# A change to a kernel

A Trainium2 kernel in Tile for eight cores. Each change is traced through the code before it is run; then its result is given, and at the end why.

## The inputs

From the reference program:

~~~python
kernel_name = 'mk_prb_d1_jaxref_r4_431418'
~~~

The reference program's inputs, by name, type and shape, before any split over the cores:

~~~text
L0_attn_hidden_states: bfloat16 [8, 512, 512]
L0_attn_w_q: bfloat16 [512, 512]
L0_attn_w_kv: bfloat16 [64, 512]
L0_attn_w_proj: bfloat16 [512, 512]
L0_attn_b_proj: bfloat16 [512]
L0_ffn_gate_w: bfloat16 [32, 512]
L0_ffn_gate_bias: bfloat16 [32]
L0_ffn_fc1_w: bfloat16 [256, 512]
L0_ffn_fc2_w: bfloat16 [512, 256]
L0_ffn_w1: bfloat16 [32, 256, 256]
L0_ffn_w2: bfloat16 [32, 256, 256]
L0_ffn_shared_up_w: bfloat16 [1024, 512]
L0_ffn_shared_down_w: bfloat16 [512, 1024]
~~~

## The kernel

This version passes the check below.

~~~python
import numpy as np
import ml_dtypes
import concourse.tile as tile
import concourse.bass as bass
from concourse import mybir
from concourse.dve_ops import TENSOR_MUL_SAT, TENSOR_TENSOR_REDUCE_ADD_MIN
from concourse.libnrt import (PhysicalAddress, get_dma_mask_from_physical,
                              logical_to_physical_core_id)
F32 = mybir.dt.float32
BF = mybir.dt.bfloat16
FP16 = mybir.dt.float16
U16 = mybir.dt.uint16
U32 = mybir.dt.uint32
I32 = mybir.dt.int32
AF = mybir.ActivationFunctionType
ALU = mybir.AluOpType
AX = mybir.AxisListType
NBF = ml_dtypes.bfloat16
def input_shard_spec():
    return {"L0_attn_hidden_states": (("core_a", "core_b", "hbm"), None, None)}
def _tables():
    d = 32
    inv = 1.0 / 10000.0 ** (np.arange(0, d, 2, dtype=np.float32) / d)
    t = np.arange(512, dtype=np.float32)
    fr = np.einsum("i,j->ij", t, inv)
    fr = np.concatenate([fr, fr], -1)
    sb = (np.arange(0, d, 2, dtype=np.float32) + 0.4 * d) / (1.4 * d)
    pw = (t - 256) / 128
    sc = sb[None, :] ** pw[:, None]
    sc = np.concatenate([sc, sc], -1)
    sgn = np.concatenate([-np.ones(16), np.ones(16)])[None, :]
    cq, sq = np.cos(fr) * sc, np.sin(fr) * sc * sgn
    ck, sk = np.cos(fr) / sc / 32, np.sin(fr) / sc / 32 * sgn
    tb = np.stack([cq, sq, ck, sk], 1)
    return np.ascontiguousarray(
        tb.reshape(4, 128, 4, 32).transpose(1, 0, 2, 3)).astype(np.float32)
def kernel(tc, ins, outs):
    nc = tc.nc
    x = ins["L0_attn_hidden_states"][0]
    W = {k[3:]: v for k, v in ins.items()}
    of = outs[0].rearrange("b s f -> (b s) f")
    E = mybir.EngineType
    p_ = np.arange(128)
    cb = np.zeros((128, 768), np.float32)
    cb[:, 0:128] = np.eye(128)
    cb[:, 128:256] = p_[:, None] < p_[None, :]
    cb[:, 640:768] = np.triu(np.full((128, 128), -1e30), 1)
    ch = np.zeros((128, 184), np.float16)
    ch[:, 0:16] = np.arange(16)
    ch[:, 16:48] = np.arange(32) - 32
    ch[:, 48:176] = (p_[:, None] % 16 == p_[None, :] % 16)
    ch[:, 176:184] = (p_[:, None] // 16 == np.arange(8)[None, :])
    tb_ = _tables().reshape(128, 512).astype(NBF)
    c16_d = nc.inline_tensor(np.concatenate([cb.astype(NBF).view(np.uint16), tb_.view(np.uint16),
                                             ch.view(np.uint16)], 1), "c16_c")
    cf = np.zeros((128, 4 + 512), np.float32)
    cf[:, 0:4] = p_[:, None] + 128 * np.arange(4)[None, :]
    cf[:, 4:] = _tables().reshape(128, 512)
    cf_d = nc.inline_tensor(cf, "cf_c")
    with tc.sbuf_pool(name="s", bufs=1) as sp, tc.psum_pool(name="pa", bufs=1) as pa:
        def T(shape, dt, name, bufs=1, tag=None):
            return sp.tile(shape, dt, name=name, bufs=bufs, tag=tag or name)
        def PS(name, shape=(128, 512), dt=F32, tag="mm", bufs=None, pool=pa):
            bufs = bufs or {"mm": 2}.get(tag, 1)
            return pool.tile(list(shape), dt, name=name, tag=tag, bufs=bufs)
        man = tc.manual_schedule(engines={E.PE, E.Activation, E.DVE, E.SP, E.Pool})
        man.__enter__()
        def tload(dst, src):
            return nc.sync.dma_start_transpose(out=dst, in_=src)
        def loadT(name, src, cols, **kw):
            t = T([128, cols // 128, src.shape[0]], BF, name, **kw)
            tload(t[:], src)
            return t
        xs = T([128, 4, 512], BF, "xs")
        for b in range(4):
            (nc.sync if b < 2 else nc.scalar).dma_start(out=xs[:, b, :], in_=x[b * 128:(b + 1) * 128, :])
        gT = loadT("gT", W["ffn_gate_w"][:, :], 512)
        xT = loadT("xT", x, 512, tag="b4")
        cct = T([128, 1464], U16, "cct")
        nc.sync.dma_start(out=cct[:], in_=c16_d[:, :])
        cbt = cct[:, 0:768].bitcast(BF)
        tabh = cct[:, 768:1280].bitcast(BF).rearrange("p (b k d) -> p b k d", b=4, k=4)
        cht = cct[:, 1280:1464].bitcast(FP16)
        idn, tri = cbt[:, 0:128], cbt[:, 128:256]
        gbias = T([128, 32], BF, "gbias")
        nc.scalar.dma_start(out=gbias[:],
                            in_=W["ffn_gate_bias"].rearrange("(o e) -> o e", o=1).broadcast_to([128, 32]))
        ones = T([128, 128], BF, "ones")
        nc.vector.memset(ones[:], 1.0)
        warm = T([128, 1], F32, "warm")
        nc.vector.memset(warm[:], 1.0)
        epst = T([128, 2], F32, "epst")
        nc.vector.memset(epst[:, 0:1], 1e-5)
        nc.vector.memset(epst[:, 1:2], 1e-30)
        nc.scalar.preload_act_table_set("natural_log_exp_and_others")
        wkvT = loadT("wkvT", W["attn_w_kv"][:, :], 512)
        cft = T([128, 516], F32, "cft")
        nc.sync.dma_start(out=cft[:], in_=cf_d[:, :])
        tab = cft[:, 4:516].rearrange("p (b k d) -> p b k d", b=4, k=4)
        wqT = loadT("wqT", W["attn_w_q"][:, :], 512)
        fc1T = loadT("fc1T", W["ffn_fc1_w"][:, :], 512)
        upT = loadT("upT", W["ffn_shared_up_w"][:, :], 512)
        w1f = W["ffn_w1"].rearrange("e i l -> (e i) l")
        w2f = W["ffn_w2"].rearrange("e l i -> (e l) i")
        w1T = [[T([128, 2, 1024], BF, f"w1T{g}{i}") for i in range(2)] for g in range(4)]
        w2T = [[T([128, 2, 1024], BF, f"w2T{g}{i}") for i in range(2)] for g in range(4)]
        downT = T([128, 8, 512], BF, "downT", 1, "upT")
        projT = T([128, 4, 512], BF, "projT")
        fc2T = T([128, 2, 512], BF, "fc2T", 1, "fc1T")
        bpr = T([128, 512], BF, "bpr")
        def wload():
            for g in range(4):
                for i in range(2):
                    r0 = g * 2048 + i * 1024
                    yield tload(w1T[g][i][:], w1f[r0:r0 + 1024, :])
                    yield tload(w2T[g][i][:], w2f[r0:r0 + 1024, :])
                if g == 1:
                    yield nc.sync.dma_start(out=bpr[0:1, :], in_=W["attn_b_proj"].rearrange("(o e) -> o e", o=1))
                    yield tload(downT[:, 0:4, :], W["ffn_shared_down_w"][:, 0:512])
                    yield tload(downT[:, 4:8, :], W["ffn_shared_down_w"][:, 512:1024])
            yield tload(projT[:], W["attn_w_proj"][:, :])
            yield tload(fc2T[:], W["ffn_fc2_w"][:, :])
        wl = wload()
        def wnext(n):
            for _ in range(n):
                next(wl, None)
        wnext(3)
        gsc = T([128, 4, 8], F32, "gsc")
        nc.gpsimd.memset(gsc[:], -1e30)
        g2 = T([128, 4, 8], F32, "g2")
        nc.gpsimd.memset(g2[:], 3e38)
        idx = T([128, 136], U16, "idx")
        nc.gpsimd.memset(idx[:, 128:136], 0)
        idw = T([128, 40], U16, "idw")
        nc.gpsimd.memset(idw[:, 32:40], 0)
        sw = T([128, 2, 4, 128], BF, "sw")
        nc.gpsimd.memset(sw[:], 0.0)
        swT = T([128, 512, 2], BF, "swT")
        cidx = T([128, 4, 40], U16, "cidx")
        nc.gpsimd.memset(cidx[:], 0)
        vaug = T([128, 4, 33], BF, "vaug")
        nc.gpsimd.memset(vaug[:, :, 32:33], 1.0)
        nc.gpsimd.memset(bpr[:], 0.0)
        yg = [T([128, 516, 2], BF, f"yg{g}") for g in range(4)]
        for g in range(4):
            nc.gpsimd.memset(yg[g][:], 0.0)
        st = T([128, 4, 6], F32, "st")
        mv = T([128, 4, 2], F32, "mv")
        rs = T([128, 4], F32, "rs")
        xn = T([128, 4, 512], BF, "xn", 1, "xnon")
        xnT = T([128, 4, 512], BF, "xnT")
        for b in range(4):
            nc.vector.bn_stats(out=st[:, b, :], in_=xs[:, b, :])
            nc.vector.bn_aggr(out=mv[:, b, :], in_=st[:, b, :])
        nc.scalar.activation(rs[:], mv[:, :, 1], AF.Ln, bias=epst[:, 0:1])
        nc.scalar.activation(rs[:], rs[:], AF.Exp, scale=-0.5)
        pb1_cm = tc.psum_pool(name="pb1", bufs=1)
        pb1 = pb1_cm.__enter__()
        GA = lambda name, shape, dt=F32: PS(name, shape, dt, tag="ga", bufs=2, pool=pb1)
        pg = GA("pg", (128, 5, 32))
        for c in range(4):
            nc.tensor.matmul(pg[:, 4, :], lhsT=ones[:], rhs=gT[:, c, :], start=(c == 0), stop=False,
                             skip_group_check=True)
        for b in range(4):
            for c in range(4):
                nc.tensor.matmul(pg[:, b, :], lhsT=xT[:, c, b * 128:(b + 1) * 128], rhs=gT[:, c, :],
                                 start=False, stop=(b == 3 and c == 3), skip_group_check=True)
        bce = lambda ap: ap.unsqueeze(2).broadcast_to([128, 4, 32])
        lg = T([128, 4, 32], F32, "lg")
        gs = T([128, 32], F32, "gs")
        tmp = T([128, 4, 32], F32, "tmpg")
        sg = T([128, 4, 32], F32, "sg")
        def normv(b):
            nc.vector.tensor_scalar(xn[:, b, :], xs[:, b, :], mv[:, b, 0:1], rs[:, b:b + 1],
                                    op0=ALU.subtract, op1=ALU.mult)
        def norm(b):
            if b < 2:
                normv(b)
            pt = PS(f"xt{b}", (128, 4, 128), BF, tag="q", bufs=2, pool=pb1)
            for c in range(4):
                nc.tensor.transpose(pt[:, c, :], xn[:, b, c * 128:(c + 1) * 128], idn)
            return pt
        xt = {}
        for b in range(2):
            xt[b] = norm(b)
        for b in (2, 3):
            normv(b)
        nc.vector.tensor_copy(gs[:], pg[:, 4, :])
        nc.vector.tensor_tensor(tmp[:], gs[:].unsqueeze(1).broadcast_to([128, 4, 32]), bce(mv[:, :, 0]), ALU.mult)
        nc.vector.tensor_tensor(lg[:], pg[:, 0:4, :], tmp[:], ALU.subtract)
        nc.vector.tensor_tensor(lg[:], lg[:], bce(rs[:]), ALU.mult)
        nc.scalar.activation(sg[:], lg[:], AF.Exp, scale=-1.0)
        for b in range(4):
            if b > 1:
                xt[b] = norm(b)
            nc.scalar.copy(xnT[:, :, b * 128:(b + 1) * 128], xt[b][:])
        nc.vector.tensor_scalar(sg[:], sg[:], 1.0, None, op0=ALU.add)
        nc.vector.reciprocal(sg[:], sg[:])
        sb = T([128, 4, 32], F32, "sb")
        nc.vector.tensor_tensor(sb[:], sg[:], gbias[:].unsqueeze(1).broadcast_to([128, 4, 32]), ALU.add)
        hs = T([128, 8, 512], BF, "hs")
        def up(i, tag):
            p = PS(f"up{i}", tag=tag, pool=pa if tag != "pp" else psp)
            for c in range(4):
                nc.tensor.matmul(p[:], lhsT=upT[:, c, i * 128:(i + 1) * 128], rhs=xnT[:, c, :],
                                 start=(c == 0), stop=(c == 3))
            nc.scalar.activation(hs[:, i, :], p[:], AF.Relu)
        def sq(i, dve):
            if dve:
                nc.vector.tensor_tensor(hs[:, i, :], hs[:, i, :], hs[:, i, :], ALU.mult)
            else:
                nc.scalar.activation(hs[:, i, :], hs[:, i, :], AF.Square)
        pk = PS("pk", (128, 4, 64), tag="mm")
        for b in range(4):
            for c in range(4):
                nc.tensor.matmul(pk[:, b, :], lhsT=xnT[:, c, b * 128:(b + 1) * 128], rhs=wkvT[:, c, :],
                                 start=(b == 0 and c == 0), stop=(b == 3 and c == 3), skip_group_check=True)
        kf = T([128, 4, 32], F32, "kf")
        nc.scalar.copy(kf[:], pk[:, :, 0:32])
        nc.scalar.copy(vaug[:, :, 0:32], pk[:, :, 32:64])
        pq, qf = {}, {}
        def qproj(b):
            pq[b] = PS(f"pq{b}", tag="q", pool=pb1, bufs=2)
            for c in range(4):
                nc.tensor.matmul(pq[b][:], lhsT=xnT[:, c, b * 128:(b + 1) * 128], rhs=wqT[:, c, :],
                                 start=(c == 0), stop=(c == 3))
            tag = "pb" if b in (0, 3) else "pT"
            qf[b] = T([128, 16, 32], BF if b < 3 else F32, f"qf{b}", {"pb": 2, "pT": 3}[tag], tag)
            nc.scalar.copy(qf[b][:].rearrange("p h d -> p (h d)"), pq[b][:])
        qproj(0)
        t8 = T([128, 16, 8], F32, "t8")
        for i in range(16):
            nc.vector.max(t8[:, i, :], sb[:, i // 4, (i % 4) * 8:(i % 4) * 8 + 8])
        t8v = t8[:].rearrange("p (b g) k -> p b g k", b=4)
        nc.vector.tensor_tensor(gsc[:, :, 0:4], t8v[:, :, :, 0], t8v[:, :, :, 1], ALU.add)
        g8 = T([128, 4, 8], F32, "g8")
        for b in range(4):
            nc.vector.max(g8[:, b, :], gsc[:, b, :])
        nc.vector.tensor_copy(g2[:, :, 0:2], g8[:, :, 0:2])
        gm = T([128, 4, 8], F32, "gm")
        for b in range(4):
            nc.vector.match_replace(gm[:, b, :], g2[:, b, :], gsc[:, b, :], -2e30)
        sel = T([128, 4, 4], BF, "sel")
        nc.vector.tensor_scalar(sel[:], gm[:, :, 0:4], -2e30, None, op0=ALU.is_equal)
        pr = GA("pr", (128, 5, 4))
        nc.tensor.matmul(pr[:, 0:4, :], lhsT=tri, rhs=sel[:], start=True, stop=False, skip_group_check=True)
        for b in range(3):
            nc.tensor.matmul(pr[:, b + 1:4, :], lhsT=ones[:],
                             rhs=sel[:, b:b + 1, :].broadcast_to([128, 3 - b, 4]),
                             start=False, stop=False, skip_group_check=True)
        for b in range(4):
            nc.tensor.matmul(pr[:, 4, :], lhsT=ones[:], rhs=sel[:, b, :], start=False, stop=(b == 3),
                             skip_group_check=True)
        qproj(3)
        xlp = T([128, 512, 2], BF, "xlp")
        def xlat(l):
            p = PS(f"xl{l}", tag=f"y{l}")
            for c in range(4):
                nc.tensor.matmul(p[:], lhsT=fc1T[:, c, l * 128:(l + 1) * 128], rhs=xnT[:, c, :],
                                 start=(c == 0), stop=(c == 3))
            nc.scalar.copy(xlp[:, :, l], p[:])
        xlat(0)
        qkT = T([128, 4, 5, 128], BF, "qkT")
        qk = [T([128, 640], BF, f"qk{b}") for b in range(4)]
        k1 = T([128, 2, 4, 32], F32, "k1", 3, "h")
        pl = nc.gpsimd
        pl.tensor_tensor(k1[:, 0], kf[:], tab[:, :, 2, :], ALU.mult)
        pl.tensor_tensor(k1[:, 1, :, 0:16], kf[:, :, 16:32], tab[:, :, 3, 0:16], ALU.mult)
        pl.tensor_tensor(k1[:, 1, :, 16:32], kf[:, :, 0:16], tab[:, :, 3, 16:32], ALU.mult)
        for b in range(4):
            pl.tensor_tensor(qk[b][:, 512:640].rearrange("p (j d) -> p j d", j=4),
                             k1[:, 0, b:b + 1, :].broadcast_to([128, 4, 32]),
                             k1[:, 1, b:b + 1, :].broadcast_to([128, 4, 32]), ALU.add)
        def rotary_ops(b, eng):
            dt, tb = (BF, tabh) if b < 3 else (F32, tab)
            q1 = T([128, 16, 32], dt, f"q1{b}", 3, "t")
            q2 = T([128, 16, 32], dt, f"q2{b}", 3, "h")
            pv = qf[b]
            bc = lambda k, lo, hi: tb[:, b, k, lo:hi].unsqueeze(1).broadcast_to([128, 16, hi - lo])
            yield eng.tensor_tensor(q1[:], pv[:], bc(0, 0, 32), ALU.mult)
            yield eng.tensor_tensor(q2[:, :, 0:16], pv[:, :, 16:32], bc(1, 0, 16), ALU.mult)
            yield eng.tensor_tensor(q2[:, :, 16:32], pv[:, :, 0:16], bc(1, 16, 32), ALU.mult)
            yield eng.tensor_tensor(qk[b][:, 0:512].rearrange("p (h d) -> p h d", d=32), q1[:], q2[:], ALU.add)
        def rotary(b, eng):
            for _ in rotary_ops(b, eng):
                pass
        def flip(b):
            tload(qkT[:, b], qk[b][:])
        rotary(3, nc.gpsimd)
        regs, shp, py, hh = {}, {}, {}, {}
        def load_counts():
            for en in (E.PE, E.Activation, E.DVE):
                _, regs[en] = nc.values_load_multi_w_load_instructions(
                    cnti[0:1, 0:4], engines=[en], min_val=1, max_val=512,
                    skip_runtime_bounds_check_because="counts of 512 tokens, at least 1")
            for g in range(4):
                n_pe, n_act, n_dve = regs[E.PE][g], regs[E.Activation][g], regs[E.DVE][g]
                sp1, sp2 = nc.tensor.shape_register(2 * g), nc.tensor.shape_register(2 * g + 1)
                nc.tensor.move_shape([sp1, sp2], [[(1, n_pe)], [(2, n_pe)]])
                sa1, sa2, sa3 = (nc.scalar.shape_register(3 * g + i) for i in range(3))
                nc.scalar.move_shape([sa1, sa2, sa3], [[(1, n_act), (512, 2)], [(1, n_act)], [(2, n_act)]])
                sv = (nc.vector.shape_register(2 * g), nc.vector.shape_register(2 * g + 1))
                nc.vector.move_shape(list(sv), [[(1, n_dve)], [(2, n_dve)]])
                shp[g] = (sp1, sp2, sa1, sa2, sa3, sv)
        msb = T([128, 4, 32], F32, "msb")
        gneg = T([128, 4, 4], F32, "gneg")
        v = T([128, 4, 4], F32, "v")
        m8 = T([128, 4, 8], F32, "m8")
        p16 = T([128, 4, 4], F32, "p16")
        c16 = T([128, 4, 4], F32, "c16")
        mk = T([128, 4, 32], F32, "mk")
        cw = T([128, 4, 32], F32, "cw")
        ws = T([128, 4], F32, "ws")
        b16 = T([128, 16, 32], FP16, "b16", 6, "swb")
        a16 = T([128, 16, 16], FP16, "a16")
        a16r = T([128, 16, 8, 16], FP16, "a16r", 3, "pT")
        nc.vector.tensor_scalar(gneg[:], gm[:, :, 0:4], -2e30, -1e30, op0=ALU.not_equal, op1=ALU.mult)
        nc.vector.tensor_tensor(msb[:].rearrange("p b (g k) -> p b g k", g=4),
                                sb[:].rearrange("p b (g k) -> p b g k", g=4),
                                gneg[:].unsqueeze(3).broadcast_to([128, 4, 4, 8]), ALU.add)
        for b in range(4):
            nc.vector.max(m8[:, b, :], msb[:, b, :])
        nc.vector.scalar_tensor_tensor(v[:], pr[:, 0:4, :], -512.0, sel[:], op0=ALU.add, op1=ALU.mult)
        for b in range(4):
            nc.vector.match_replace(mk[:, b, :], m8[:, b, :], msb[:, b, :], -2e30)
        nc.vector.tensor_scalar(p16[:], v[:], 0.0625, -0.46875, op0=ALU.mult, op1=ALU.add)
        nc.vector.scalar_tensor_tensor(cw[:], mk[:], -2e30, sg[:], op0=ALU.is_equal, op1=ALU.mult)
        nc.vector.tensor_scalar(c16[:], p16[:], 12582912.0, -12582912.0, op0=ALU.add, op1=ALU.add)
        nc.vector.tensor_reduce(ws[:], cw[:], axis=AX.X, op=ALU.add)
        nc.vector.scalar_tensor_tensor(p16[:], c16[:], -16.0, v[:], op0=ALU.mult, op1=ALU.add)
        nc.vector.reciprocal(ws[:], ws[:])
        nc.vector.tensor_tensor(a16[:], cht[:, 0:16].unsqueeze(1).broadcast_to([128, 16, 16]),
                                p16[:].rearrange("p b g -> p (b g)").unsqueeze(2).broadcast_to([128, 16, 16]),
                                ALU.is_equal)
        nc.vector.scalar_tensor_tensor(cw[:], cw[:], 2.5, bce(ws[:]), op0=ALU.mult, op1=ALU.mult)
        nc.scalar.activation(cw[:], cw[:], AF.Ln, bias=epst[:, 1:2])
        for l in range(2):
            nc.scalar.activation(sw[:, l].rearrange("p b (g z) -> p b g z", g=4)[:, :, :, 0:4],
                                 cw[:].rearrange("p b (g a l) -> p b g a l", g=4, l=2)[:, :, :, :, l], AF.Exp, scale=0.5)
        xlat(1)
        qproj(1)
        nc.vector.tensor_tensor(a16[:].rearrange("p (b g) m -> p b (g m)", b=4),
                                a16[:].rearrange("p (b g) m -> p b (g m)", b=4),
                                cft[:, 0:4].unsqueeze(2).broadcast_to([128, 4, 64]), ALU.mult)
        nc.vector.tensor_tensor(b16[:], cht[:, 16:48].unsqueeze(1).broadcast_to([128, 16, 32]),
                                c16[:].rearrange("p b g -> p (b g)").unsqueeze(2).broadcast_to([128, 16, 32]),
                                ALU.is_equal)
        for i in (0, 8):
            nc.vector.tensor_copy(a16r[:, i:i + 8],
                                  a16[:, i:i + 8, :].unsqueeze(2).broadcast_to([128, 8, 8, 16]))
        cnti = T([128, 4], I32, "cnti")
        nc.vector.tensor_scalar(cnti[:], pr[:, 4, :], 1.0, None, op0=ALU.max)
        xpos = T([128, 4, 4, 8], FP16, "xpos")
        nc.vector.tensor_tensor(xpos[:].rearrange("p g b j -> p b g j"),
                                cht[:, 176:184].unsqueeze(1).unsqueeze(1).broadcast_to([128, 4, 4, 8]),
                                v[:].unsqueeze(3).broadcast_to([128, 4, 4, 8]), ALU.mult)
        pw = [PS(f"pw{l}", (128, 4, 128), BF, tag="mm") for l in range(2)]
        for l in range(2):
            for b in range(4):
                nc.tensor.transpose(pw[l][:, b, :], sw[:, l, b, :], idn)
            (nc.vector.tensor_copy, nc.scalar.copy)[l](swT[:, :, l], pw[l][:].rearrange("p b t -> p (b t)"))
        pi = GA("pi", (128, 128))
        for b in range(4):
            for g in range(4):
                nc.tensor.matmul(pi[:, g * 32:(g + 1) * 32],
                                 lhsT=a16r[:, b * 4 + g].rearrange("p a b -> p (a b)"),
                                 rhs=b16[:, b * 4 + g, :], start=(b == 0 and g == 0), stop=(b == 3 and g == 3),
                                 skip_group_check=True)
        qproj(2)
        r0 = rotary_ops(0, nc.vector)
        next(r0)
        next(r0)
        for g in range(4):
            nc.vector.tensor_copy(idw[32 * g:32 * g + 32, 0:32], pi[32 * g:32 * g + 32, g * 32:(g + 1) * 32])
        nc.vector.tensor_copy(idx[:, 0:128], pi[:])
        for _ in r0:
            pass
        flip(0)
        wnext(1)
        load_counts()
        pc = GA("pc", (128, 128))
        nc.tensor.matmul(pc[:], lhsT=cht[:, 48:176], rhs=xpos[:].rearrange("p g b j -> p (g b j)"),
                         start=True, stop=True)
        up(0, "y0")
        up(1, "y1")
        rotary(1, nc.vector)
        flip(1)
        nc.vector.tensor_scalar(cidx[:, :, 0:32], pc[:].rearrange("p (g c) -> p g c", g=4), 512.0, None, op0=ALU.add)
        rotary(2, nc.vector)
        xg = T([128, 4, 516, 2], BF, "xg")
        swg = T([128, 516, 2], BF, "swg")
        nc.gpsimd.indirect_copy(out=swg[:].rearrange("p s l -> p (s l)").bitcast(F32),
                                data=swT[:].rearrange("p s l -> p (s l)").bitcast(F32),
                                idxs=idw[:, 0:33], i_know_this_is_slow=True)
        rw = [swg] + [T([128, 512, 2], BF, f"rw{a}") for a in range(1, 4)]
        for a in range(1, 4):
            nc.sync.dma_start(out=rw[a][0:128:32], in_=swg[a:128:32, 0:512, :])
        flip(2)
        flip(3)
        wnext(1)
        for g in range(4):
            nc.gpsimd.indirect_copy(out=xg[:, g].rearrange("p s l -> p (s l)").bitcast(F32),
                                    data=xlp[:].rearrange("p s l -> p (s l)").bitcast(F32),
                                    idxs=idx[:, g * 32:g * 32 + 33], i_know_this_is_slow=True)
        swb = []
        for g in range(4):
            for a in range(4):
                t = T([128, 512, 2], BF, f"swb{g}{a}", 6, "swb")
                nc.gpsimd.partition_broadcast(t[:].rearrange("p s l -> p (s l)"),
                                              rw[a][32 * g:32 * g + 1, 0:512, :].rearrange("p s l -> p (s l)"))
                swb.append(t)
        nc.gpsimd.tensor_tensor(warm[:], warm[:], warm[:], ALU.add)
        pb1_cm.__exit__(None, None, None)
        ps_cm = tc.psum_pool(name="pb2", bufs=1, reuse_waits="tile")
        psp = ps_cm.__enter__()
        on = T([128, 4, 512], BF, "on", 1, "xnon")
        oT = T([128, 4, 4, 128], BF, "oT", 1, "wqT")
        class Batch:
            def __init__(self, b, n):
                self.b, self.n, self.nk = b, n, 128 * (b + 1)
                self.U = {0: 4, 1: 2, 2: 1, 3: 1}[b]
                self.ps = {}
            def scores(self, half):
                b, n, U, nk = self.b, self.n, self.U, self.nk
                js = (2 * half, 2 * half + 1)
                for j in js:
                    self.ps[j] = PS(f"s{b}_{n}_{j}", tag="s", bufs=3, pool=psp)
                for u in range(U):
                    for j in js:
                        nc.tensor.matmul(self.ps[j][:, u * nk:(u + 1) * nk],
                                         lhsT=qkT[32 * j:32 * j + 32, b, n * U + u, :],
                                         rhs=qkT[32 * j:32 * j + 32, 0:b + 1, 4, :], start=True, stop=True)
            def softmax(self, j):
                U, nk = self.U, self.nk
                if j == 0:
                    self.pb = T([128, U, 4, nk], BF, f"pb{self.b}{self.n}", 2, "pb")
                ms = []
                for u in range(U):
                    s1 = self.ps[j][:, u * nk:(u + 1) * nk]
                    nmx = T([128, 1], F32, f"nmx{self.b}{self.n}{u}{j}", 8, "nmx")
                    nc.vector.custom_op(TENSOR_TENSOR_REDUCE_ADD_MIN, out=s1, in0=s1,
                                        in1=cbt[:, 768 - nk:768], s0=3e38, s1=-1.0,
                                        accum_out=nmx[:])
                    ms.append((s1, nmx))
                    if u < U - 1:
                        yield
                for u, (s1, nmx) in enumerate(ms):
                    nc.scalar.activation(self.pb[:, u, j, :], s1, AF.Exp, bias=nmx[:], scale=-1.0)
            def flip_pe(self, j, eng):
                if j == 0:
                    self.pT = T([128, 4, 4, 128], BF, f"pT{self.b}{self.n}", 3, "pT")
                p = PS(f"fl{self.b}{self.n}{j}", (128, 4, 128), BF, tag="mm")
                for kb in range(4):
                    nc.tensor.transpose(p[:, kb, :], self.pb[:, 0, j, kb * 128:(kb + 1) * 128], idn)
                eng(self.pT[:, j], p[:])
            def flip(self):
                b, n, U = self.b, self.n, self.U
                self.pT = T([128, U * 4, b + 1, 128], BF, f"pT{b}{n}", 3, "pT")
                nc.sync.dma_start_transpose(out=self.pT[:].rearrange("p h k q -> p (h k) q"),
                                            in_=self.pb[:].rearrange("p u j k -> p (u j k)"))
            def av(self):
                b, n, U, pT = self.b, self.n, self.U, self.pT
                for w in range((U + 1) // 2):
                    u0, u1 = 2 * w, min(2 * w + 2, U)
                    nh = 4 * (u1 - u0)
                    po = PS(f"po{b}{n}{w}", (128, nh, 33), tag="pp", pool=psp)
                    for h in range(nh):
                        for kb in range(b + 1):
                            nc.tensor.matmul(po[:, h, :], lhsT=pT[:, u0 * 4 + h, kb, :], rhs=vaug[:, kb, :],
                                             start=(h == 0 and kb == 0), stop=(h == nh - 1 and kb == b),
                                             skip_group_check=True)
                    rc = T([128, 8], F32, f"rc{b}{n}{w}", 2, "rc")
                    nc.vector.reciprocal(rc[:, 0:nh], po[:, :, 32])
                    h0 = (n * U + u0) * 4
                    nc.vector.tensor_tensor(
                        on[:, b, h0 * 32:(h0 + nh) * 32].rearrange("p (h d) -> p h d", d=32), po[:, :, 0:32],
                        rc[:, 0:nh].unsqueeze(2).broadcast_to([128, nh, 32]), ALU.mult)
            def out_t(self):
                b = self.b
                last = (self.n + 1) * self.U
                if b == 3:
                    cs = [self.n]
                else:
                    cs = range(4) if last == 4 else []
                if cs:
                    pt = PS(f"ot{b}{self.n}", (128, 4, 128), BF, tag="pp", pool=psp)
                    for c in cs:
                        nc.tensor.transpose(pt[:, c, :], on[:, b, c * 128:(c + 1) * 128], idn)
                    nc.scalar.copy(oT[:, b, cs[0]:cs[-1] + 1], pt[:, cs[0]:cs[-1] + 1, :])
        def ffn1(x_):
            g, e = divmod(x_, 8)
            sp1, sp2, sa1, sa2, sa3, sv = shp[g]
            o = (e % 4) * 256
            t = T([128, 2, 512], BF, f"t{x_}", 3, "t")
            h = hh[x_] = T([128, 2, 512], BF, f"h{x_}", 3, "h")
            for i in range(2):
                if i:
                    yield
                p = PS(f"u{x_}{i}")
                for l in range(2):
                    nc.tensor.matmul(p[:].shape_from_register(sp1),
                                     lhsT=w1T[g][e // 4][:, l, o + i * 128:o + i * 128 + 128],
                                     rhs=xg[:, g, 0:512, l].shape_from_register(sp2),
                                     start=(l == 0), stop=(l == 1))
                nc.vector.custom_op(TENSOR_MUL_SAT, out=t[:, i, :].shape_from_register(sv[0]),
                                    in0=p[:].shape_from_register(sv[0]),
                                    in1=swb[4 * g + e // 2][:, 0:512, e % 2].shape_from_register(sv[1]),
                                    s0=3e38, s1=0.0)
            nc.scalar.activation(h[:].shape_from_register(sa1), t[:].shape_from_register(sa1), AF.Square)
        def ffn2(x_):
            g, e = divmod(x_, 8)
            sp1, sp2, sa1, sa2, sa3, sv = shp[g]
            o = (e % 4) * 256
            if e == 0:
                py[g] = [PS(f"py{g}{l}", tag=f"y{l}") for l in range(2)]
            for l in range(2):
                for i in range(2):
                    nc.tensor.matmul(py[g][l][:].shape_from_register(sp1),
                                     lhsT=w2T[g][e // 4][:, i, o + l * 128:o + l * 128 + 128],
                                     rhs=hh[x_][:, i, :].shape_from_register(sp1),
                                     start=(e == 0 and i == 0), stop=(e == 7 and i == 1))
            if e == 7:
                for l in range(2):
                    nc.scalar.activation(yg[g][:, 0:512, l].shape_from_register(sa3),
                                         py[g][l][:].shape_from_register(sa2), AF.Copy)
        acc = [T([128, 2, 512], F32, f"acc{i}", 1, f"w1T0{i}") for i in range(2)]
        dn = {}
        def down(b, half):
            if half == 0:
                dn[b] = PS(f"dn{b}", tag="pp", pool=psp)
            p = dn[b]
            for c in range(4 * half, 4 * half + 4):
                nc.tensor.matmul(p[:], lhsT=hs[:, c, b * 128:(b + 1) * 128], rhs=downT[:, c, :],
                                 start=(c == 0), stop=False)
            if half == 0:
                nc.tensor.matmul(p[:], lhsT=ones[:], rhs=bpr[:], start=False, stop=False)
            else:
                nc.tensor.matmul(p[:], lhsT=idn, rhs=xs[:, b, :], start=False, stop=True)
                nc.scalar.copy(acc[b // 2][:, b % 2, :], p[:])
        yab = T([128, 2, 516, 2], BF, "yab", 1, "b4")
        ylT = T([128, 512, 2], BF, "ylT", 1, "xlp")
        def gather(g):
            nc.gpsimd.indirect_copy(out=yab[:, g % 2].rearrange("p s l -> p (s l)").bitcast(F32),
                                    data=yg[g][:].rearrange("p s l -> p (s l)").bitcast(F32),
                                    idxs=cidx[:, g, 0:33], i_know_this_is_slow=True)
        def join(g):
            a = yab[:, 0, 0:512, :] if g == 1 else ylT[:]
            (nc.vector if g == 3 else nc.gpsimd).tensor_tensor(ylT[:], a, yab[:, g % 2, 0:512, :], ALU.add)
        outp = {}
        def proj(b, cs=range(4), stop=False):
            if b not in outp:
                outp[b] = PS(f"out{b}", tag=f"y{b % 2}")
            for c in cs:
                nc.tensor.matmul(outp[b][:], lhsT=oT[:, b, c, :], rhs=projT[:, c, :], start=(c == 0), stop=stop)
        gath = [nc.dram_tensor(f"gath{b}", [8, 128, 512], BF) for b in range(4)]
        order = (0, 1, 2, 3)
        def fc2(b, stop=True):
            for c in range(2):
                nc.tensor.matmul(outp[b][:], lhsT=ylT[:, b * 128:(b + 1) * 128, c], rhs=fc2T[:, c, :],
                                 start=False, stop=(stop and c == 1))
        def finish(b):
            nc.vector.tensor_tensor(xs[:, b, :], outp[b][:], acc[b // 2][:, b % 2, :], ALU.add)
            nc.sync.dma_start(out=of[b * 128:(b + 1) * 128, :], in_=xs[:, b, :])
        bs = [Batch(0, 0)] + [Batch(1, n) for n in range(2)] + [Batch(2, n) for n in range(4)] + \
             [Batch(3, n) for n in range(4)]
        def pair(p):
            if p < 22:
                bs[p // 2].scores(p % 2)
        def flip_late(m):
            if m >= 36:
                bs[m // 4].flip_pe(m % 4, nc.vector.tensor_copy if m in (41, 43) else nc.scalar.copy)
        pair(0)
        for m in range(44):
            k = m - 4
            B, j = divmod(m, 4)
            sm = bs[B].softmax(j)
            f1 = ffn1(k) if 0 <= k < 32 else iter(())
            next(sm, None)
            next(f1, None)
            for _ in sm:
                pass
            for _ in f1:
                pass
            if j == 3 and B < 9:
                bs[B].flip()
            if m < 3:
                for i in (2 + 2 * m, 3 + 2 * m):
                    up(i, ("y1", "pp", "y0")[i % 3])
            if m == 0:
                pair(1)
            if m >= 36 and 2 <= k < 34:
                ffn2(k - 2)
            if m == 37:
                gather(3)
            if j % 2 == 1 and m > 1:
                pair((m + 1) // 2)
            if 5 <= B < 9 and j < 2:
                down(B - 5, j)
            if 1 < B < 10 and j == 2:
                bs[B - 2].av()
            if 1 < B < 10 and j == 3:
                bs[B - 2].out_t()
            if m < 36 and 2 <= k < 34:
                ffn2(k - 2)
            flip_late(m - 1)
            if 12 <= m < 20:
                sq(m - 12, m % 2 == 1)
            if j in (1, 3):
                wnext(1)
            if k == 20:
                gather(0)
                gather(1)
                join(1)
            if k == 27:
                gather(2)
                join(2)
            if m in (38, 39):
                proj(m - 38)
            if m == 40:
                join(3)
                fc2(0)
                bs[8].av()
            if m == 41:
                fc2(1)
                finish(0)
                bs[8].out_t()
                proj(2)
                fc2(2)
            if m == 42:
                finish(1)
                bs[9].av()
            if m == 43:
                finish(2)
                bs[9].out_t()
                proj(3, range(3))
                fc2(3, False)
        flip_late(43)
        bs[10].av()
        bs[10].out_t()
        proj(3, (3,), True)
        finish(3)
        ps_cm.__exit__(None, None, None)
        man.__exit__(None, None, None)
        with tc.collective(replica_groups=[list(range(8))], shared_outs=[g[:] for g in gath], sems=4) as cc:
            for arm in tc.SwitchCoreId([mybir.EngineType.Pool], n=512):
                rank = arm.logical % 8
                root = logical_to_physical_core_id(arm.logical - rank, arm.node_id_4 & 1, trn_type="TRN2")
                if rank:
                    pad = PhysicalAddress.from_phys(root, node_id=arm.node_id_4)
                    mask = get_dma_mask_from_physical(arm.pa.phys, root)
                    for b in order:
                        cc.remote_dma(gath[b][rank], xs[:, b, :], remote_sem=cc.sems[b],
                                      pid=pad.pnc, routing_id=pad.rid, dma_engine_mask=mask)
                else:
                    tot = 0
                    cc.wait_entry_barrier(synchronizes=[g[:] for g in gath])
                    for r in range(1, 8):
                        ph = logical_to_physical_core_id(arm.logical + r, arm.node_id_4 & 1, trn_type="TRN2")
                        tot += bin(get_dma_mask_from_physical(ph, root)).count("1")
                    for b in order:
                        cc.wait_inc(cc.sems[b], tot, acquire=[gath[b][:]])
                        nc.gpsimd.dma_start(out=outs[0][1:8, b * 128:(b + 1) * 128, :], in_=gath[b][1:8])
~~~

## The check

Each version is built for the chip and then run in the instruction-level simulator with its race detector on. The run must end, and the outputs must be finite and agree with the reference within bounds. A version can fail by a data race, a semaphore race, a deadlock, NaN or inf, wrong values, a read of memory that it has not written, or a refusal by the build. The simulator fills memory that was never written with NaN and refuses most reads of bytes that still belong to an earlier tile. Tile gives a tile its slot at its first write; tiles of one tag take their slots in the order in which the code first writes them, while other ready work may be reordered; a deadlock over slots is found when the kernel is built. The race detector takes semaphore waits and drains, with what follows from them, as order. Queue order serves between TensorE's matmuls and transposes, except in the row-tile case below; on another engine it does not order a compute instruction's write after an earlier compute instruction's read, whatever the distance. It also counts as data races, when nothing orders them, two engines on one PSUM bank and 32-partition quadrant, reads included; two matmuls from different row tiles of one tiling mode into one bank and quadrant; and two Pool instructions in which different Q7 cores both read or both write the same 16 partitions, the cores being counted from each operand's start partition. A wait on an engine's compute instruction covers its earlier compute instructions. Most reads of SBUF or PSUM bytes last written under another tensor's name are refused, padding included.

## Change 1, to the kernel above

~~~diff
--- before.py
+++ after.py
@@ -448,11 +448,11 @@
                     nc.scalar.activation(self.pb[:, u, j, :], s1, AF.Exp, bias=nmx[:], scale=-1.0)
             def flip_pe(self, j, eng):
                 if j == 0:
-                    self.pT = T([128, 4, 4, 128], BF, f"pT{self.b}{self.n}", 3, "pT")
+                    self.pT = T([128, 4, self.b + 1, 128], BF, f"pT{self.b}{self.n}", 3, "pT")
                 p = PS(f"fl{self.b}{self.n}{j}", (128, 4, 128), BF, tag="mm")
-                for kb in range(4):
+                for kb in range(self.b + 1):
                     nc.tensor.transpose(p[:, kb, :], self.pb[:, 0, j, kb * 128:(kb + 1) * 128], idn)
-                eng(self.pT[:, j], p[:])
+                eng(self.pT[:, j], p[:, 0:self.b + 1, :])
             def flip(self):
                 b, n, U = self.b, self.n, self.U
                 self.pT = T([128, U * 4, b + 1, 128], BF, f"pT{b}{n}", 3, "pT")
@@ -545,7 +545,7 @@
                                     idxs=cidx[:, g, 0:33], i_know_this_is_slow=True)
         def join(g):
             a = yab[:, 0, 0:512, :] if g == 1 else ylT[:]
-            (nc.vector if g == 3 else nc.gpsimd).tensor_tensor(ylT[:], a, yab[:, g % 2, 0:512, :], ALU.add)
+            (nc.vector if g > 1 else nc.gpsimd).tensor_tensor(ylT[:], a, yab[:, g % 2, 0:512, :], ALU.add)
         outp = {}
         def proj(b, cs=range(4), stop=False):
             if b not in outp:
@@ -567,73 +567,113 @@
             if p < 22:
                 bs[p // 2].scores(p % 2)
         def flip_late(m):
-            if m >= 36:
-                bs[m // 4].flip_pe(m % 4, nc.vector.tensor_copy if m in (41, 43) else nc.scalar.copy)
-        pair(0)
-        for m in range(44):
-            k = m - 4
-            B, j = divmod(m, 4)
-            sm = bs[B].softmax(j)
-            f1 = ffn1(k) if 0 <= k < 32 else iter(())
+            bs[m // 4].flip_pe(m % 4, nc.vector.tensor_copy if m % 2 else nc.scalar.copy)
+        def step(m, k):
+            B, j = (-1, -1) if m is None else divmod(m, 4)
+            sm = iter(()) if m is None else bs[B].softmax(j)
+            f1 = iter(()) if k is None else ffn1(k)
             next(sm, None)
             next(f1, None)
             for _ in sm:
                 pass
             for _ in f1:
                 pass
-            if j == 3 and B < 9:
+            if j == 3 and B < 6:
                 bs[B].flip()
+            if m is not None and m > 1 and j % 2 == 1:
+                pair((m + 1) // 2)
+        pair(0)
+        for m in range(4):
+            step(m, None)
             if m < 3:
                 for i in (2 + 2 * m, 3 + 2 * m):
                     up(i, ("y1", "pp", "y0")[i % 3])
             if m == 0:
                 pair(1)
-            if m >= 36 and 2 <= k < 34:
+        wnext(2)
+        nd = 0
+        for k in range(32):
+            m = None if k % 4 == 3 else 4 + 3 * (k // 4) + k % 4
+            step(m, k)
+            if m is None:
+                if k in (3, 7):
+                    for i in range(k - 3, k + 1):
+                        sq(i, i % 2 == 1)
+                else:
+                    down(nd // 2, nd % 2)
+                    nd += 1
+            else:
+                B, j = divmod(m, 4)
+                if B > 1 and j == 2:
+                    bs[B - 2].av()
+                if B > 1 and j == 3:
+                    bs[B - 2].out_t()
+            if k > 1:
                 ffn2(k - 2)
-            if m == 37:
-                gather(3)
-            if j % 2 == 1 and m > 1:
-                pair((m + 1) // 2)
-            if 5 <= B < 9 and j < 2:
-                down(B - 5, j)
-            if 1 < B < 10 and j == 2:
-                bs[B - 2].av()
-            if 1 < B < 10 and j == 3:
-                bs[B - 2].out_t()
-            if m < 36 and 2 <= k < 34:
-                ffn2(k - 2)
-            flip_late(m - 1)
-            if 12 <= m < 20:
-                sq(m - 12, m % 2 == 1)
-            if j in (1, 3):
+            if k % 2 == 1:
                 wnext(1)
             if k == 20:
                 gather(0)
                 gather(1)
                 join(1)
-            if k == 27:
+            if k == 28:
                 gather(2)
+        wnext(30)
+        for m in range(28, 44):
+            step(m, None)
+            if m == 28:
+                ffn2(30)
                 join(2)
-            if m in (38, 39):
-                proj(m - 38)
-            if m == 40:
+                flip_late(24)
+                flip_late(25)
+                bs[5].av()
+            elif m == 29:
+                ffn2(31)
+                gather(3)
+                flip_late(26)
+                flip_late(27)
+                bs[5].out_t()
+            elif m == 30:
+                proj(0)
+                proj(1)
+                flip_late(28)
+                bs[6].av()
+            elif m == 31:
                 join(3)
                 fc2(0)
-                bs[8].av()
-            if m == 41:
+                bs[6].out_t()
+                flip_late(29)
+            elif m == 32:
+                finish(0)
                 fc2(1)
-                finish(0)
-                bs[8].out_t()
+                flip_late(30)
+            elif m == 33:
+                finish(1)
+                down(3, 0)
+                down(3, 1)
+                flip_late(31)
+            elif m == 34:
                 proj(2)
                 fc2(2)
+                flip_late(32)
+                bs[7].av()
+            elif m == 35:
+                finish(2)
+                bs[7].out_t()
+                flip_late(33)
+            else:
+                flip_late(m - 2)
+            if m == 38:
+                bs[8].av()
+            if m == 39:
+                bs[8].out_t()
             if m == 42:
-                finish(1)
                 bs[9].av()
             if m == 43:
-                finish(2)
                 bs[9].out_t()
                 proj(3, range(3))
                 fc2(3, False)
+        flip_late(42)
         flip_late(43)
         bs[10].av()
         bs[10].out_t()
~~~

### Trace

1. Hunks in order, without judgement.
   - `flip_pe`: the pT tile becomes `[128, 4, self.b + 1, 128]` (tag "pT", 3 slots). The transposes run over `range(self.b + 1)`, and the copy takes `p[:, 0:self.b + 1, :]` (PSUM tag "mm").
   - `join`: g = 2 moves from Pool to DVE; it touches `ylT` and `yab`.
   - `flip_late`: the guard `m >= 36` goes, and the copy engine alternates with the parity of m.
   - The main loop is split: four leading softmax steps, 32 FFN steps carrying m = 4..27, then m = 28..43. `step` holds softmax, ffn1, the DMA flip (now B < 6) and `pair`.
   - Placements of `wnext`, `sq`, `down`, `av`, `out_t`, `ffn2`, `gather`, `join`, `proj`, `fc2` and `finish` all move. Tags concerned: "pb" (2), "pT" (3), "s" (3), "mm" (2), "pp" (1), "y0"/"y1" (1).

2. `flip_pe` shapes. The first batch flipped on PE is now bs[6]. The list gives bs[0] = Batch(0,0), bs[1..2] = Batch(1,·), bs[3..6] = Batch(2,·), bs[7..10] = Batch(3,·). So bs[6] has b = 2, U = 1, nk = 384. `self.pb[:, 0, j, kb * 128:(kb + 1) * 128]` with kb = 0..2 covers exactly 384 columns. Only the three written blocks of `p` are copied, and `av` reads `pT[:, u0 * 4 + h, kb, :]` for h < 4, kb < 3. No unwritten byte is read.

3. Index mapping of the middle loop: `m = None if k % 4 == 3 else 4 + 3 * (k // 4) + k % 4`. k = 0,1,2 gives m = 4,5,6; k = 3 gives None; k = 12,13,14 gives 13,14,15; k = 28,29,30 gives 25,26,27; k = 31 gives None. Each m from 4 to 27 occurs once, so all scores and softmaxes are issued. `pair` still follows each odd j, with m = 0 served by `pair(1)`; tag "s" keeps its pattern.

4. Weight loads. `wload` yields 21 times; 3 + 1 + 1 are taken before the loop, ending with w1T10. `wnext(2)` takes w2T10 and w1T11. Odd k then gives: k = 1 w2T11, 3 bpr, 5 and 7 the halves of downT, 9 w1T20, 17 w1T30, 21 w1T31, 23 w2T31, 25 projT, 27 fc2T. First uses: w1T11 at k = 12, w1T20 at 16, w1T30 at 24, w1T31 at 28, w2T31 in `ffn2(28)` at k = 30. Each load is issued before its use. downT takes upT's slot, whose last reader is `up(7)` at m = 2.

5. hs and acc. `sq(0..3)` runs at k = 3 and `sq(4..7)` at k = 7; the first `down` comes at k = 11. `acc[0]` takes w1T00's slot, last read by `ffn1(3)`, and is first written at k = 15. The order holds here.

6. "pp" slots. `bufs = bufs or {"mm": 2}.get(tag, 1)` gives "pp" one slot in `psp`. Its users: `up` for i = 4 and 7, `po` in `av`, `ot` in `out_t`, and `dn[b]`. The `dn[b]` tile is created in half 0 and read only in half 1, by `nc.scalar.copy(acc[b // 2][:, b % 2, :], p[:])`. Question: does any other "pp" tile get its first write between the halves? In the old loop the halves sat at j = 0 and j = 1 of one batch, with `av` at j = 2, so nothing came between.

7. New loop by hand. The branch `down(nd // 2, nd % 2)` runs when m is None and k is not 3 or 7.
   - k = 11: nd = 0, `down(0, 0)`. PE writes four matmuls plus the bias matmul into dn[0]; no stop, no reader yet.
   - k = 12: m = 13, B = 3, j = 1. No "pp" use.
   - k = 13: m = 14, B = 3, j = 2. `if B > 1 and j == 2: bs[B - 2].av()` runs bs[1].av(). U = 2, so w = 0 only: `po = PS(..., tag="pp", pool=psp)`, and its first matmul on PE needs the "pp" slot.
   - k = 14: m = 15, j = 3, `bs[1].out_t()`. last = 2 and b = 1, so `cs` is empty and no tile is taken.
   - k = 15: nd = 1, `down(0, 1)`: PE finishes dn[0], then ScalarE copies it.

8. The first matmul of `po` at k = 13 therefore waits for dn[0] to be released. That release depends on all of dn[0]'s accessors, including the k = 15 matmuls and the copy. Those matmuls stand after `po` on the same engine, under `tc.manual_schedule(engines={E.PE, ...})`. Could slot order save it? Tiles of a tag are first written in code order, dn[0] before po, and dn[0] is still live. Could PE run the k = 15 matmuls first? The Trainium skill's TensorE page says MATMULs stay in program order and only LDWEIGHTS is pulled ahead. The wait closes on itself: po → release of dn[0] → matmuls of `down(0, 1)` → behind po on PE.

9. The same pattern recurs: dn[1] opens at k = 19 (nd = 2) and closes at k = 23. Between them k = 21 gives m = 20, B = 5, j = 0, and k = 20 gives m = 19, B = 4, j = 3, where `out_t` of bs[2] has last = 4, so it takes an `ot` tile in "pp". That is a second cycle. The tail calls `down(3, 0)` and `down(3, 1)` back to back at m = 33, with nothing between.

10. "pb" and "pT" in the tail. pb of batch 8 (m = 32) needs batch 6's slot, whose flips 24..27 are issued at m = 28 and 29. Batch 9 (m = 36) needs batch 7's, flipped at m = 30..33. Batch 10 (m = 40) needs batch 8's, flipped at m = 34..37. For pT, batch 8 (m = 34) follows av(5) at m = 28, batch 9 (m = 38) follows av(6) at m = 30, and batch 10 (m = 42) follows av(7) at m = 34. Each `av` comes after its four flips. No cycle here.

11. "y" tags and joins. py[3] is evacuated by `ffn2(31)` at m = 29 and `proj(0)`, `proj(1)` follow at m = 30. `finish(0)` at m = 32 precedes `proj(2)` at m = 34, and `finish(1)` at m = 33 precedes `proj(3)` at m = 43. `join(2)` on DVE reads SBUF bf16 tiles, a legal operand set. The cross-engine order from `gather(2)` and to `gather(3)` and `fc2` comes from tracked dependencies on yab and ylT.

12. Weighing: everything traced closes except tag "pp". The cycle at k = 13 does not depend on timing, because one slot, one live tile and one in-order engine fix it. It would be met when slots are assigned, before any value could be computed. The forecast is a deadlock over PSUM slots, found at build.

Verdict before the run: it deadlocks (chance of passing: 3 in 100).

### Result

The version deadlocked.

~~~text
concourse.bass_interp.DeadlockException: Deadlock detected!
Tile po100_1106 (needed by I-1107, InstMatmult from kernel.py::469) is waiting for a slot of tag 'pp' of pool 'pb2' (bufs=1); all of that tag's slots are held by dn0_1059.
Tile swb31_630 (needed by I-631, InstPartitionBroadcast from kernel.py::409) is waiting for a slot of tag 'swb' of pool 's' (bufs=6); all of that tag's slots are held by swb13_618, swb20_620, swb21_622, swb22_624, swb23_626, swb30_628.
If the tiles on a line above must be live at the same time, raise bufs= for their tag or give some of them another tag.
Core 0, ins I-633, InstPartitionBroadcast from kernel.py::409 deadlocked waiting for instruction I-631, InstPartitionBroadcast from kernel.py::409 to start in instruction I-633
Core 0, ins I-635, InstPartitionBroadcast from kernel.py::409 deadlocked waiting for instruction I-633, InstPartitionBroadcast from kernel.py::409 to start in instruction I-635
Core 0, ins I-636, InstTensorTensor from kernel.py::412 deadlocked waiting for instruction I-635, InstPartitionBroadcast from kernel.py::409 to start in instruction I-636
Core 0, ins I-1108, InstMatmult from kernel.py::469 deadlocked waiting for instruction I-1107, InstMatmult from kernel.py::469 to start in instruction I-1108
Core 0, ins I-1109, InstMatmult from kernel.py::469 deadlocked waiting for instruction I-1108, InstMatmult from kernel.py::469 to start in instruction I-1109
Core 0, ins I-1112, InstMatmult from kernel.py::469 deadlocked waiting for in
~~~

## Trying a fix

Steps 7 and 8 found it: `po100_1106` waits at I-1107 for the one "pp" slot, held by `dn0_1059`. The `swb31_630` line follows from the stopped FFN. Step 9's dn[1] and likewise dn[2] repeat the slip; a repair must keep both halves together.

~~~diff
--- before.py
+++ after.py
@@ -601,5 +601,7 @@
                         sq(i, i % 2 == 1)
                 else:
-                    down(nd // 2, nd % 2)
+                    if nd % 2:
+                        down(nd // 2, 0)
+                        down(nd // 2, 1)
                     nd += 1
             else:
~~~

dn[0], dn[1] and dn[2] now open and close within k = 15, 23 and 31, so no `po` or `ot` tile comes between. Each acc part is still written at the same step, before its `finish`, and no space is added. The remaining risk is a fault the deadlock hid in the tail, but the pb, pT, "s", "h" and y slots recount cleanly in program order, so a pass is likely. Chance of passing: 88 in 100.

The patched version passed the check.

The pass confirms that no other "pp" tile begins between the halves; the patched version was not run on a chip. This cures the fault for the check. It gives up the spread of `down` over k = 11, 19 and 27, which now do none. "must keep both halves together" is too strong: it is enough that no other "pp" tile begins between them. Both halves at k = 11, 19 and 27 would also do so, untested.

## Why change 1 failed

The rule that decides the case is that a tile's slot is freed only after its last use, and a later tile that needs that slot cannot start before that. It comes from the code, with `bufs` of 1 for "pp", and from the message. Before the change the halves stood at j = 0 and j = 1 of one batch, and `av` at j = 2, so no "pp" tile fell between.

On a chip. The build stops while the instructions are being ordered, so no program exists and nothing reaches a chip.

The trace in hindsight. The forecast was right, and steps 6 to 8 decided it.

Step 9 leaves out the details of `dn[2]`: it opens at k = 27 and closes at k = 31, while k = 29 gives m = 26, B = 6, j = 2 and so runs bs[4].av(). The cycle of `dn[1]` over the `ot` tile of bs[2] at k = 20 follows from the code, but the failing run stopped before it. The patched version has neither.

In step 10, "Each `av` comes after its four flips" holds for batches 6 to 10; batch 5 has one DMA flip. Step 11 names an order to `gather(3)` that `join(2)` does not need: it reads half 0 of `yab`, and `gather(3)` writes half 1, which `join(1)` read before. The pass also settles, for the simulator, the doubts closed in steps 2, 4, 10 and 11, and that of step 5 with the first `down` at k = 15 instead of k = 11.

To carry over. When a reschedule spreads the opening and closing halves of a PSUM accumulation over different loop trips, list every tile of the same tag first written between them. With bufs=1 and PE's matmuls held in the written order by `tc.manual_schedule`, a single one whose first write is a matmul or a transpose on TensorE closes a cycle.
